# A change to a kernel

A Trainium2 kernel in Tile. Each change is traced through the code before it is run; then its result is given, and at the end why.

## The inputs

The reference program's inputs, by name, type and shape:

~~~text
L0_attn_x: float32 [8, 512, 128]
L0_attn_W_attn: float32 [128, 384]
L0_attn_W_proj: float32 [128, 128]
L0_ffn_router_w: float32 [128, 8]
L0_ffn_w1: float32 [8, 128, 512]
L0_ffn_w2: float32 [8, 512, 128]
L0_c: float32 [8, 128]
L0_wmod: float32 [128, 768]
L1_attn_w_in: float32 [128, 384]
L1_attn_w_gate: float32 [128, 256]
L1_attn_b_gate: float32 [256]
L1_attn_amplitudes: float32 [16, 21]
L1_attn_sharpness: float32 [16, 21]
L1_attn_offsets: float32 [16, 21]
L1_ffn_g1: float32 [128]
L1_ffn_Wq: float32 [128, 128]
L1_ffn_Wdkv: float32 [128, 64]
L1_ffn_Wuk: float32 [64, 128]
L1_ffn_Wuv: float32 [64, 128]
L1_ffn_Wo: float32 [128, 128]
L1_ffn_g2: float32 [128]
L1_ffn_gate_w: float32 [128, 8]
L1_ffn_w1: float32 [8, 128, 256]
L1_ffn_w2: float32 [8, 256, 128]
L1_c: float32 [8, 128]
L1_wmod: float32 [128, 768]
~~~

## The kernel

This version passes the check below. Parts that the changes do not touch are left out, as marked.

~~~python
import math
from collections import defaultdict
from itertools import chain
from contextlib import ExitStack
import concourse.bass as bass
import concourse.tile as tile
from concourse import mybir
from concourse.masks import make_identity
from concourse._compat import with_exitstack
F32 = mybir.dt.float32
F32R = mybir.dt.float32r
BF16 = mybir.dt.bfloat16
I32 = mybir.dt.int32
U32 = mybir.dt.uint32
AF = mybir.ActivationFunctionType
ALU = mybir.AluOpType
AX = mybir.AxisListType
PSUM = bass.MemoryType.PSUM
DRAM = bass.MemoryType.DRAM
B, T, D = 8, 512, 128
P = 128
NB = T // P
HS = 8
NH = 16
NL = 64
NIT = 6
NE0, F0 = 8, 512
NE1, F1 = 8, 256
CAP = B * T // NE0
LAT = 64
NK = 21
class Ring:
    def __init__(self, items):
        self.items, self.n = items, 0
        self.n_items = len(items)
    def next(self):
        t = self.items[self.n % len(self.items)]
        self.n += 1
        return t
class Slots:
    def __init__(self):
        self.due = defaultdict(list)
    def at(self, slot, fn):
        self.due[slot].append(fn)
    def run(self, slot):
        while self.due[slot]:
            self.due[slot].pop(0)()
class K:
    def __init__(self, ctx, tc, A, out):
        self.ctx, self.tc, self.nc, self.A, self.out = ctx, tc, tc.nc, A, out
    def setup(self, first=0):
        nc, tc, ctx = self.nc, self.tc, self.ctx
        self.cp = cp = ctx.enter_context(tc.tile_pool(name="cp", bufs=1))
        self.dr = dr = ctx.enter_context(tc.tile_pool(name="dr", bufs=1, space=DRAM))
        self.ident = cp.tile([P, P], F32, name="ident")
        make_identity(nc, self.ident)
        self.mhalf = cp.tile([P, NB], F32, name="mhalf")
        nc.gpsimd.memset(self.mhalf, -0.5)
        self.cmask = cp.tile([P, 4], F32, name="cmask")
# ... lines 60 to 65 left out
        self.heads = cp.tile([NH, P], F32, name="heads")
# ... lines 67 to 72 left out
        self.rank = cp.tile([P, NB, NE0], F32, name="rank")
# ... lines 74 to 76 left out
        self.modd = [dr.tile([B, 6, D], F32, name=f"modd{l}") for l in range(2)]
        self.modT = cp.tile([P, 2, 2, B], F32, name="modT")
        self.xd = [self.A["L0_attn_x"]] + [dr.tile([B, T, D], F32, name=f"x{n}d") for n in range(1, 4)] + [self.out]
    def load_x(self, pool, n, b, tag, bufs=1):
        t = pool.tile([P, NB, D], F32, tag=tag, name=f"{tag}{n}_{b}", bufs=bufs)
        self.nc.sync.dma_start(out=t, in_=self.xd[0 if n == self.first else n][b].rearrange("(i p) d -> p i d", p=P))
        return t
    def store_x(self, t, n, b):
        self.nc.sync.dma_start(out=self.xd[n][b].rearrange("(i p) d -> p i d", p=P), in_=t)
    def pmul(self, out, in_, scalar):
        self.nc.gpsimd.tensor_scalar(out, in_, scalar, 0.0, ALU.mult, ALU.add)
# ... lines 88 to 124 left out
    def load_mod_bc(self, pool, l, b, j, n=1, bufs=2):
        t = pool.tile([P, n, D], F32, tag=f"mbc{j}", name=f"mbc{l}_{b}_{j}", bufs=bufs)
        self.nc.sync.dma_start(out=t, in_=self.modd[l][b : b + 1, j : j + n, :].to_broadcast([P, n, D]))
        return t
    def norm_stats(self, pool, src, eps, rms, key):
        nc = self.nc
        st = pool.tile([P, NB, 6], F32, tag="st", name=f"st{key}")
        mv = pool.tile([P, NB, 2], F32, tag="mv", name=f"mv{key}")
# ... lines 133 to 135 left out
        r = pool.tile([P, 2, NB], F32, tag="rs", name=f"rs{key}")
        ve = pool.tile([P, NB], F32, tag="ve", name=f"ve{key}")
# ... lines 138 to 148 left out
    def normalize(self, pool, src, eps, rms, key, tag="xn", bufs=1):
        nc = self.nc
        r = self.norm_stats(pool, src, eps, rms, key)
        xn = pool.tile([P, NB, D], F32, tag=tag, name=f"{tag}{key}", bufs=bufs)
        for i in range(NB):
            if rms:
                self.pmul(xn[:, i, :], src[:, i, :], r[:, 0, i : i + 1])
            else:
                nc.gpsimd.tensor_scalar(
                    xn[:, i, :], src[:, i, :], r[:, 0, i : i + 1], r[:, 1, i : i + 1], ALU.mult, ALU.add
                )
        return xn
    def transposed(self, pool, bank, xn, scale, bias, key, tag="hT"):
        nc = self.nc
        pt = bank(f"pt{key}")
        for i in range(NB):
            nc.tensor.transpose(pt[:, i * P : i * P + P], xn[:, i, :], self.ident)
        hT = pool.tile([P, T], F32, tag=tag, name=f"{tag}{key}", bufs=1)
        nc.scalar.activation(out=hT, in_=pt, func=AF.Identity, scale=scale, bias=bias)
        return hT
    def split(self, pool, src, key, tag, scale=1.0, n=T, bufs=1):
        nc = self.nc
        hi = pool.tile([P, n], F32R, tag=tag + "h", name=f"{tag}h{key}", bufs=bufs)
        lo = pool.tile([P, n], F32R, tag=tag + "l", name=f"{tag}l{key}", bufs=bufs)
        nc.scalar.activation(out=hi, in_=src, func=AF.Copy, scale=scale)
        nc.vector.scalar_tensor_tensor(lo, src, scale, hi.bitcast(F32), ALU.mult, ALU.subtract)
        return hi, lo
    def place(self, eng, dst, parts, s, n):
        for cl, part in enumerate(parts):
            eng.dma_start(
                out=dst[32 * cl : 32 * cl + 32, :n].bitcast(F32),
                in_=part[32 * s : 32 * s + 32, :n].bitcast(F32),
            )
    def l0_attn(self, routed, tabled):
        nc, tc = self.nc, self.tc
        with ExitStack() as ctx:
            wp = ctx.enter_context(tc.tile_pool(name="a_w", bufs=1))
            dr = ctx.enter_context(tc.tile_pool(name="a_d", bufs=2, space=DRAM))
            wk = ctx.enter_context(tc.tile_pool(name="a_k", bufs=1))
            psum = ctx.enter_context(tc.tile_pool(name="a_p", bufs=1, space=PSUM))
            bank = lambda tag, bufs: lambda key: psum.tile([P, 512], F32, tag=tag, name=f"{tag}{key}", bufs=bufs)
            psF, psB, psL, psI = bank("f", 2), bank("b", 2), bank("l", 1), bank("iv", 3)
            wide = lambda key: wk.tile([P, T], F32, tag="LT", name=key, bufs=5)
# ... lines 192 to 194 left out
            wnat = wp.tile([P, 3 * D], F32, name="wnat")
            nc.sync.dma_start(out=wnat, in_=self.A["L0_attn_W_attn"])
            wpj = wp.tile([P, D], F32, name="wpj")
            nc.sync.dma_start(out=wpj, in_=self.A["L0_attn_W_proj"])
            S = [dict(n_max=False, l_max=False) for _ in range(B)]
            def norm(b):
                x = first[b] if b < 2 else self.load_x(wk, 0, b, "xi", 2)
                S[b]["xn"] = self.normalize(wk, x, 1e-5, False, f"a{b}", bufs=3)
                yield
            next(norm(0))
            next(mods[0])
            wrep = wp.tile([P, 2, 4, P], F32, name="wrep")
# ... lines 207 to 213 left out
            low = wp.tile([P, 2, 2], F32, name="low")
            part = wp.tile([P, 4], F32, name="part")
# ... lines 216 to 221 left out
            neg = wp.tile([32, 4, NL], F32, name="neg")
            nc.vector.memset(neg, 0.0)
            pick = wp.tile([32, 4], F32, name="pick")
# ... lines 225 to 228 left out
            onesbd = wp.tile([P, P], F32, name="onesbd")
# ... lines 230 to 232 left out
            qd = [dr.tile([NH, 4, HS, T], F32, name=f"aqd{i}", bufs=1) for i in range(4)]
            kd = [dr.tile([NH, 4, HS, T], F32, name=f"akd{i}", bufs=1) for i in range(2)]
            st = dict(qd=Ring(qd), kd=Ring(kd))
            q4r = Ring([wp.tile([P, 4, T], F32R, name=f"q4{i}") for i in range(2)])
            k4r = Ring([wp.tile([P, 4, T], F32R, name=f"k4{i}") for i in range(2)])
            def ring(n, shape, name, dt=F32):
                return Ring([wp.tile(shape, dt, name=f"{name}{i}") for i in range(n)])
# ... lines 240 to 243 left out
            def fill(i):
# ... lines 245 to 255 left out
                if i < 2:
# ... lines 257 to 261 left out
                    for nm, val in (("qd", 0.0), ("kd", -1.0)):
                        f = wk.tile([P, T], F32, tag="ys", name=f"fill{nm}{i}")
# ... lines 264 to 272 left out
            def prep(b):
# ... lines 274 to 284 left out
                hl = wk.tile([P, NL], F32, tag="hl", name=f"hl{b}")
                nc.vector.tensor_reduce(hl, hT.rearrange("p (l w) -> p l w", w=8), AX.X, ALU.add)
                for t, nm in enumerate("qk"):
# ... lines 288 to 293 left out
                    f = d[nm + "f"] = wk.tile([P, 4, NL], F32, tag=nm + "f", name=f"{nm}f{b}", bufs=2)
                    nc.scalar.activation(out=f, in_=p4, func=AF.Copy, scale=0.125)
                    hi = wk.tile([P, 4, NL], F32R, tag="lh", name=f"{nm}lh{b}")
                    nc.scalar.activation(out=hi, in_=p4, func=AF.Copy, scale=0.125)
                    g = wk.tile([P, 4, NL], F32R, tag="lg", name=f"{nm}lg{b}")
# ... lines 299 to 317 left out
            def fetch(b, nm, r):
                d = S[b]
                t = d[nm + "4"] = r.next()
                for h in range(2):
                    nc.sync.dma_start(
                        out=t[:, 2 * h : 2 * h + 2].bitcast(F32),
                        in_=d[nm][8 * h : 8 * h + 8].rearrange("(s c) l d t -> (c l d) s t", c=4),
                    )
                yield
            def fetch_q(b):
                return fetch(b, "q", q4r)
            def fetch_k(b):
                return fetch(b, "k", k4r)
            def n_max(b):
                d = S[b]
                MN = wk.tile([P, 8], F32, tag="MN", name=f"MN{b}")
# ... lines 334 to 345 left out
                MLN = wk.tile([P, 2, 8], F32R, tag="MLN", name=f"MLN{b}")
# ... lines 347 to 350 left out
                MNT = wk.tile([16, P], F32R, tag="MNT", name=f"MNT{b}")
# ... lines 352 to 362 left out
            def l_max(b):
                d = S[b]
                M = wk.tile([P, NB, 4, 4], F32, tag="M", name=f"M{b}")
# ... lines 366 to 383 left out
                ML = wk.tile([P, NB, 4, 2, 4], F32R, tag="ML", name=f"ML{b}")
# ... lines 385 to 392 left out
                MT = wk.tile([32, T], F32R, tag="MT", name=f"MT{b}")
                nc.scalar.copy(MT, pt[0:32, :])
                for s in range(4):
                    nc.scalar.dma_start(
                        out=d["q4"][24:32, s, :].bitcast(F32), in_=MT[8 * s : 8 * s + 8, :].bitcast(F32)
                    )
                d["l_max"] = True
                yield
            def inverse(b):
                d = S[b]
                kx = wk.tile([P, 2, 8], F32, tag="kx", name=f"kx{b}")
                ke = wk.tile([P, 8, NL], F32, tag="ke", name=f"ke{b}")
                pk = psF(f"k{b}").rearrange("p (s r m) -> p s r m", s=4, r=2)
                for s in range(4):
                    for a, r in enumerate(halves):
                        nc.tensor.matmul(pk[r, s], lhsT=d["qf"][:, s, :], rhs=kfz[:, s, a::2, :], start=True, stop=True)
                pk = pk.rearrange("p s r m -> p (s r) m")
                nc.vector.tensor_reduce(kx[:, 0, :], pk, AX.X, ALU.max)
                nc.vector.tensor_tensor(ke, pk, kx[:, 0, :].unsqueeze(2).to_broadcast([P, 8, NL]), ALU.subtract)
                nc.scalar.activation(out=ke, in_=ke, func=AF.Exp)
                yield
                nc.vector.tensor_reduce(kx[:, 1, :], ke, AX.X, ALU.add)
                nc.vector.reciprocal(kx[:, 1, :], kx[:, 1, :])
                kst = wk.tile([P, 8, NL], F32, tag="kst", name=f"kst{b}")
                nc.vector.tensor_tensor(kst, ke, kx[:, 1, :].unsqueeze(2).to_broadcast([P, 8, NL]), ALU.mult)
                yield
                pc = psF(f"cs{b}")
                nc.tensor.matmul(pc, lhsT=onesbd, rhs=kst.rearrange("p n m -> p (n m)"), start=True, stop=True)
                rd = d["rd"] = wk.tile([P, 8], F32, tag="rd", name=f"rd{b}", bufs=3)
                nc.vector.tensor_reduce(rd, pc.rearrange("p (n m) -> p n m", n=8), AX.X, ALU.max)
                nc.vector.reciprocal(rd, rd)
                kb = d["kb"] = kbr.next()
                nc.scalar.copy(kb[0:64, :, 0:64], kst[0:64])
                self.pmul(kb[64:128, :, 64:128], kst[64:128], 1.0)
                yield
                px = psF(f"x{b}").rearrange("p (n m) -> p n m", n=8)
                for n in range(8):
                    nc.tensor.matmul(px[:, n, :], lhsT=kb[:, n, :], rhs=kst[:, n, :], start=True, stop=True)
                d["S"] = []
                for h in range(2):
                    Sx = wk.tile([P, 4, 72], F32, tag=f"Si{h}", name=f"S{b}{h}", bufs=2)
                    n = slice(4 * h, 4 * h + 4)
                    nc.vector.tensor_tensor(
                        Sx[:, :, :NL], px[:, n, :], rd[:, n].unsqueeze(2).to_broadcast([P, 4, NL]), ALU.mult
                    )
                    d["S"].append(Sx)
                d["X"] = {}
                for h in range(2):
                    spread(b, h, x0r)
                yield
            def second(b):
                d = S[b]
                assert d["n_max"]
                for h in range(2):
                    NT = wk.tile([P, NB, 512], F32, tag="NT", name=f"NT{b}{h}")
                    for j in range(NB):
                        ps = psB(f"n{b}{j}{h}")
                        for s in range(2):
                            nc.tensor.matmul(
                                ps[:, 256 * s : 256 * s + 256],
                                lhsT=d["k4"][:, 2 * h + s, j * P : j * P + P],
                                rhs=d["qz"][:, 2 * h + s].rearrange("p c l -> p (c l)"),
                                start=True,
                                stop=True,
                            )
                        nc.scalar.activation(out=NT[:, j, :], in_=ps, func=AF.Exp)
                        if j % 2:
                            yield
                    pn = psB(f"nv{b}{h}")
                    for j in range(NB):
                        for q in range(4):
                            nc.tensor.matmul(
                                pn[32 * q : 32 * q + 32, :P],
                                lhsT=d["vn"][:, j, 4 * h + q, :],
                                rhs=NT[:, j, q * P : q * P + P],
                                start=(j == 0),
                                stop=(j == NB - 1),
                            )
                    nv = wk.tile([P, P], F32, tag="nv", name=f"nvs{b}{h}")
                    nc.scalar.copy(nv, pn[:, :P])
                    yield
                    pw = psB(f"w{b}{h}")
                    nc.tensor.transpose(pw[:, :P], nv, self.ident)
                    pw4 = pw[:, :P].rearrange("p (n x) -> p n x", n=4)
                    rn = wk.tile([P, 4], F32, tag="rn", name=f"rn{b}{h}")
                    nc.vector.reciprocal(rn, pw4[:, :, 16])
                    nc.vector.tensor_tensor(rn, rn, d["rd"][:, 4 * h : 4 * h + 4], ALU.mult)
                    rows = wk.tile([P, 4, HS], F32, tag="rows", name=f"rows{b}{h}")
                    for a, r in enumerate(halves):
                        nc.vector.tensor_tensor(
                            rows[r],
                            pw4[r, :, 8 * a : 8 * a + 8],
                            rn[r].unsqueeze(2).to_broadcast([64, 4, HS]),
                            ALU.mult,
                        )
                    for n in range(4):
                        nc.tensor.matmul(
                            pw[:, P + HS * n : P + HS * n + HS], lhsT=d["kb"][:, 4 * h + n, :], rhs=rows[:, n, :],
                            start=True, stop=True,
                        )
                    nc.scalar.copy(
                        d["S"][h][:, :, NL:], pw[:, P : P + 4 * HS].rearrange("p (n x) -> p n x", n=4)
                    )
                    yield
            def spread(b, h, ring=None):
                if ring:
                    S[b]["X"][h] = ring[h].next()
                X = S[b]["X"][h]
                nc.scalar.copy(X[0:64, :, 0:64], S[b]["S"][h][0:64, :, :NL])
                self.pmul(X[64:128, :, 64:128], S[b]["S"][h][64:128, :, :NL], 1.0)
            def square(b, it, h):
                d = S[b]
                Sx = d["S"][h]
                c = slice(NL, 72) if it == NIT - 1 else slice(0, 72)
                pY = pairs(psI(f"y{b}{it}{h}"))
                X = d["X"][h]
                for n in range(4):
                    nc.tensor.matmul(pY[:, n, :], lhsT=X[:, n, :], rhs=Sx[:, n, :], start=True, stop=True)
                S13 = wk.tile([P, 4, 72], F32, tag=f"s13{h}", name=f"s13{b}{it}{h}", bufs=2)
                self.pmul(S13[:, :, c], Sx[:, :, c], 3.25)
                Y = yr[h].next()
                U = wk.tile([P, 4, 72], F32, tag=f"U{h}", name=f"U{b}{it}{h}", bufs=2)
                d["it", h] = Y, U, S13, c
                def consume():
                    for a in halves:
                        nc.scalar.copy(Y[a, :, a], pY[a, :, :NL])
                    nc.vector.scalar_tensor_tensor(U[:, :, c], Sx[:, :, c], 7.0, pY[:, :, c], ALU.mult, ALU.subtract)
                    nc.vector.scalar_tensor_tensor(S13[:, :, c], pY[:, :, c], -3.75, S13[:, :, c], ALU.mult, ALU.add)
                later(1, consume)
            def update(b, it, h):
                d = S[b]
                Y, U, S13, c = d["it", h]
                pZ = pairs(psI(f"z{b}{it}{h}"))
                for n in range(4):
                    nc.tensor.matmul(pZ[:, n, c], lhsT=Y[:, n, :], rhs=U[:, n, c], start=True, stop=True)
                last = it == NIT - 1
                if last:
                    if h == 0:
                        d["z"] = zst.next()
                    z = d["z"].rearrange("p n (a d o) -> p n a d o", a=2, o=2)
                else:
                    Sn = wk.tile([P, 4, 72], F32, tag=f"S{h}", name=f"Sn{b}{it}{h}", bufs=3)
                def consume():
                    if last:
                        for a, r in enumerate(halves):
                            nc.vector.scalar_tensor_tensor(
                                z[r, 4 * h : 4 * h + 4, a, :, 0], pZ[r, :, c], 0.25, S13[r, :, c], ALU.mult, ALU.add
                            )
                        return
                    nc.vector.scalar_tensor_tensor(Sn[:, :, c], pZ[:, :, c], 0.25, S13[:, :, c], ALU.mult, ALU.add)
                    d["S"][h] = Sn
                    spread(b, h, xr)
                later(1, consume)
            def solve(b):
                for it in range(NIT):
                    for f in (square, update):
                        for h in range(2):
                            f(b, it, h)
                            yield
            def attend(b):
                d = S[b]
                assert d["l_max"]
                d["num"] = wk.tile([P, T], F32, tag="num", name=f"num{b}", bufs=2)
                d["den"] = dr.tile([NH, T], F32, tag="den", name=f"den{b}")
                for h in range(2):
                    LT = []
                    for q in range(4):
                        s, pp = 2 * h + q // 2, q % 2
                        ps = psB(f"l{b}{h}{q}")
                        nc.tensor.matmul(
                            ps,
                            lhsT=d["kz"][:, s, 2 * pp : 2 * pp + 2, :].rearrange("p c l -> p (c l)"),
                            rhs=d["q4"][:, s, :],
                            start=True,
                            stop=True,
                        )
                        LT.append(wk.tile([P, T], F32, tag="LT", name=f"LT{b}{h}{q}", bufs=5))
                        nc.scalar.activation(out=LT[q], in_=ps, func=AF.Exp)
                        if q % 2:
                            yield
                    py = psL(f"y{b}{h}")
                    for q in range(4):
                        nc.tensor.matmul(
                            py[32 * q : 32 * q + 32, :], lhsT=d["z"][:, 4 * h + q, :], rhs=LT[q], start=True, stop=True
                        )
                    ys = wk.tile([P, T], F32, tag="ys", name=f"ys{b}{h}")
                    nc.scalar.copy(ys, py)
                    nc.scalar.dma_start(out=d["num"][64 * h : 64 * h + 64, :], in_=ys[0:128:2, :])
                    nc.scalar.dma_start(out=d["den"][8 * h : 8 * h + 8, :], in_=ys[1:128:16, :])
            def finish(b):
                num, den = S[b]["num"], S[b]["den"]
                mb = self.load_mod_bc(wk, 0, b, 2, bufs=1)
                xr = self.load_x(wk, 0, b, "xr", 2)
                yield
                yield from self.divide(wk, dr, psL, num, den, b, 4)
                yield
                wg = wk.tile([P, D], F32, tag="wg", name=f"wg{b}")
                nc.vector.tensor_tensor(wg, wpj, mb[:, 0, :], ALU.mult)
                po = psL(f"o{b}")
                for i in range(NB):
                    nc.tensor.matmul(po[:, i * P : i * P + P], lhsT=num[:, i * P : i * P + P], rhs=wg, start=True, stop=True)
                nc.vector.tensor_tensor(xr, xr, po.rearrange("p (i d) -> p i d", i=NB), ALU.add)
                self.store_x(xr, 1, b)
                S[b]["x1"] = xr
                yield
            def route(b):
                if routed:
                    yield from self.route(b, S[b]["x1"], wk, psL, wk.tile([P, T], F32, tag="ys", name=f"hTr{b}"))
            PERIOD, LEAD = 29, 14
            AHEAD = (
                (norm, -46, 1),
                (prep, -35, 1.5),
                (fetch_k, -26, 1),
                (inverse, -25, 1.5),
                (n_max, -24, 1),
                (second, -13, 1),
            )
            AFTER = (
                (fetch_q, 44, 1),
                (l_max, 47, 0.5),
                (attend, 55, 0.5),
                (finish, 62, 1.5),
                (route, 92, 2),
            )
            start = [max(0, PERIOD * b - LEAD) for b in range(B)]
            def solving(b, k):
                if b == 0:
                    return k if k < PERIOD - LEAD else 2 * k - (PERIOD - LEAD) + 1
                if b == B - 1 and 2 * k > PERIOD:
                    return start[b] + k + PERIOD // 2
                return start[b] + 2 * k
            delay = [1] + [0] * (B - 2) + [-13]
            def drive(gen, when):
                def step(k):
                    if next(gen, self) is not self:
                        later(int(when(k + 1)) - self.slot, lambda: step(k + 1))
                slots.at(int(when(0)), lambda: step(0))
            def every(slot, n):
                return lambda k: slot + k * n
            drive(norm(1), every(-45, 1))
            drive(fill(0), every(-44, 0.5))
            drive(mods[0], every(-24, 1))
            drive(mods[1], every(-22, 1))
            drive(fill(1), every(-22, 1))
            drive(fill(2), every(0, 1))
            if tabled:
                drive(self.tisa_table(wide), every(-14, 1))
            if routed:
                self.router(wide)
            for b in range(B):
                drive(solve(b), lambda k, b=b: solving(b, k))
                for part, at, n in AHEAD:
                    if part is not norm or b > 1:
                        drive(part(b), every(start[b] + at, n))
                for part, at, n in AFTER:
                    drive(part(b), every(PERIOD * b - LEAD + delay[b] + at, n))
            for self.slot in range(-2 * PERIOD, PERIOD * (B + 4)):
                slots.run(self.slot)
    @staticmethod
    def beside(*gens):
        gens = list(gens)
        while gens:
            for g in list(gens):
                try:
                    next(g)
                except StopIteration:
                    gens.remove(g)
            yield
    def router(self, wide=None):
        nc, cp, dr = self.nc, self.cp, self.dr
        self.ebuf = dr.tile([NE0 * CAP, D], F32, name="ebuf")
        self.eout = dr.tile([NE0 * CAP, D], F32, name="eout")
        self.rw = cp.tile([P, NE0], F32, name="rw")
        nc.sync.dma_start(out=self.rw, in_=self.A["L0_ffn_router_w"])
        self.tri = cp.tile([P, P], BF16, name="tri")
        trif = wide("trif")[:, :P]
        nc.gpsimd.memset(trif, 1.0)
        nc.gpsimd.affine_select(
            out=trif, in_=trif, pattern=[[1, P]], compare_op=ALU.is_gt, fill=0.0, base=0, channel_multiplier=-1
        )
        nc.vector.tensor_copy(self.tri, trif)
        self.one = cp.tile([P, P], BF16, name="one")
        nc.vector.memset(self.one, 1.0)
        self.carry = cp.tile([P, B + 1, NE0], F32, name="carry")
        nc.vector.memset(self.carry[:, 0, :], 0.0)
        self.slotg = cp.tile([P, B, NB], I32, name="slotg")
        self.gk = cp.tile([P, B, NB], F32, name="gk")
        z = wide("zfill")
        nc.vector.memset(z, 0.0)
        for k in range(8):
            nc.scalar.dma_start(out=self.ebuf[512 * k : 512 * k + 512, :].rearrange("(p r) d -> p (r d)", p=P), in_=z)
    def route(self, b, x, wk, bank, hT):
        nc = self.nc
        SL = NE0 * CAP
        bc8 = lambda ap: ap.unsqueeze(2).to_broadcast([P, NB, NE0])
        mb = self.load_mod_bc(wk, 0, b, 3, 2, bufs=1)
        st = wk.tile([P, NB, 6], F32, tag="st", name=f"str{b}")
        mv = wk.tile([P, NB, 2], F32, tag="mvr", name=f"mvr{b}")
        for i in range(NB):
            nc.vector.bn_stats(st[:, i, :], x[:, i, :])
            nc.vector.bn_aggr(mv[:, i, :], st[:, i, :])
        r = wk.tile([P, NB], F32, tag="rr", name=f"rr{b}")
        nc.gpsimd.tensor_scalar(r, mv[:, :, 1], 1e-5, None, ALU.add)
        nc.gpsimd.tensor_tensor(r, r, self.mhalf, ALU.pow)
        yield
        h = wk.tile([P, NB, D], F32, tag="xn", name=f"h{b}", bufs=3)
        for i in range(NB):
            nc.vector.scalar_tensor_tensor(h[:, i, :], x[:, i, :], mv[:, i, 0:1], mb[:, 1, :], ALU.subtract, ALU.mult)
            nc.vector.scalar_tensor_tensor(h[:, i, :], h[:, i, :], r[:, i : i + 1], mb[:, 0, :], ALU.mult, ALU.add)
        yield
        pt = bank(f"rt{b}")
        for i in range(NB):
            nc.tensor.transpose(pt[:, i * P : i * P + P], h[:, i, :], self.ident)
        nc.scalar.copy(hT, pt)
        yield
        pl = bank(f"rl{b}")
        for i in range(NB):
            nc.tensor.matmul(
                pl[:, NE0 * i : NE0 * i + NE0], lhsT=hT[:, i * P : i * P + P], rhs=self.rw, start=True, stop=True
            )
        l = pl[:, : NB * NE0].rearrange("p (i e) -> p i e", i=NB)
        t = wk.tile([P, 4, NB], F32, tag="rt", name=f"rt{b}")
        q = wk.tile([P, 3, NB, NE0], F32, tag="rq", name=f"rq{b}")
        nc.vector.tensor_reduce(t[:, 0, :], l, AX.X, ALU.max)
        nc.vector.tensor_tensor(q[:, 0], l, bc8(t[:, 0, :]), ALU.subtract)
        nc.scalar.activation(out=q[:, 1], in_=q[:, 0], func=AF.Exp)
        nc.vector.tensor_scalar(q[:, 2], q[:, 0], 0.0, None, ALU.is_ge)
        nc.vector.tensor_tensor(q[:, 2], q[:, 2], self.rank, ALU.mult)
        nc.vector.tensor_reduce(t[:, 2, :], q[:, 2], AX.X, ALU.max)
        oh = wk.tile([P, NB, NE0], BF16, tag="oh", name=f"oh{b}")
        nc.vector.tensor_tensor(oh, q[:, 2], bc8(t[:, 2, :]), ALU.is_equal)
        nc.vector.tensor_reduce(t[:, 1, :], q[:, 1], AX.X, ALU.add)
        nc.vector.reciprocal(t[:, 1, :], t[:, 1, :])
        yield
        pp = bank(f"rp{b}")
        pos = pp[:, : NB * NE0].rearrange("p (i e) -> p i e", i=NB)
        tot = pp[:, NB * NE0 : NB * NE0 + NE0]
        for i in range(NB):
            nc.tensor.matmul(pos[:, i, :], lhsT=self.tri, rhs=oh[:, i, :], start=True, stop=(i == 0))
            for k in range(i):
                nc.tensor.matmul(pos[:, i, :], lhsT=self.one, rhs=oh[:, k, :], start=False, stop=(k == i - 1))
        for i in range(NB):
            nc.tensor.matmul(tot, lhsT=self.one, rhs=oh[:, i, :], start=(i == 0), stop=(i == NB - 1))
        nc.vector.tensor_tensor(q[:, 0], pos, self.carry[:, b : b + 1, :].to_broadcast([P, NB, NE0]), ALU.add)
        nc.vector.tensor_tensor(self.carry[:, b + 1, :], tot, self.carry[:, b, :], ALU.add)
        nc.vector.tensor_tensor(q[:, 0], q[:, 0], oh, ALU.mult)
        nc.vector.tensor_reduce(t[:, 0, :], q[:, 0], AX.X, ALU.add)
        nc.vector.tensor_scalar(t[:, 3, :], t[:, 0, :], float(CAP), None, ALU.is_lt)
        nc.vector.tensor_scalar(t[:, 2, :], t[:, 2, :], -float(CAP), float(NE0 * CAP), ALU.mult, ALU.add)
        g = wk.tile([P, 2, NB], F32, tag="rg", name=f"rg{b}")
        nc.vector.scalar_tensor_tensor(g[:, 0, :], t[:, 0, :], float(CAP - 1), t[:, 2, :], ALU.min, ALU.add)
        nc.vector.tensor_scalar(g[:, 1, :], t[:, 3, :], -float(2 * SL), float(2 * SL), ALU.mult, ALU.add)
        nc.vector.tensor_tensor(g[:, 1, :], g[:, 0, :], g[:, 1, :], ALU.add)
        slots = wk.tile([P, NB], I32, tag="slots", name=f"slots{b}", bufs=2)
        nc.vector.tensor_copy(slots, g[:, 1, :])
        nc.vector.tensor_copy(self.slotg[:, b, :], g[:, 0, :])
        nc.vector.tensor_tensor(self.gk[:, b, :], t[:, 1, :], t[:, 3, :], ALU.mult)
        yield
        for i in range(NB):
            nc.gpsimd.indirect_dma_start(
                out=self.ebuf,
                out_offset=bass.IndirectOffsetOnAxis(ap=slots[:, i : i + 1], axis=0),
                in_=h[:, i, :],
                in_offset=None,
                bounds_check=SL - 1,
                oob_is_err=False,
            )
            yield
    def experts(self, routed, beside):
        nc, tc = self.nc, self.tc
        with ExitStack() as ctx:
            wk = ctx.enter_context(tc.tile_pool(name="b_k", bufs=2))
            psum = ctx.enter_context(tc.tile_pool(name="b_p", bufs=2, space=PSUM))
            bank = lambda tag: lambda key: psum.tile([P, 512], F32, tag=tag, name=f"{tag}{key}")
            psT, psH, psO = bank("t"), bank("h"), bank("o")
            if not routed:
                self.router(lambda key: wk.tile([P, T], F32, tag="wide", name=key))
                for b in range(B):
                    x = self.load_x(wk, 1, b, "xi", 2)
                    for _ in self.route(b, x, wk, psT, wk.tile([P, T], F32, tag="hT", name=f"hTr{b}")):
                        pass
            w1, w2 = [], []
            for e in range(NE0):
                w1.append(wk.tile([P, F0], F32, tag="ew1", name=f"ew1{e}", bufs=3))
                w2.append(wk.tile([P, F0 // P, D], F32, tag="ew2", name=f"ew2{e}", bufs=3))
                nc.scalar.dma_start(out=w1[e], in_=self.A["L0_ffn_w1"][e])
                nc.scalar.dma_start(out=w2[e], in_=self.A["L0_ffn_w2"][e].rearrange("(f p) d -> p f d", p=P))
            for e in range(NE0):
                rows = slice(CAP * e, CAP * e + CAP)
                xe = wk.tile([P, NB, D], F32, tag="xe", name=f"xe{e}")
                nc.sync.dma_start(out=xe, in_=self.ebuf[rows, :].rearrange("(i p) d -> p i d", p=P))
                beside(e)
                pt = psT(f"e{e}")
                for i in range(NB):
                    nc.tensor.transpose(pt[:, i * P : i * P + P], xe[:, i, :], self.ident)
                xT = wk.tile([P, CAP], F32, tag="xT", name=f"xT{e}")
                nc.vector.tensor_copy(xT, pt)
                hid = wk.tile([P, F0 // P, CAP], F32, tag="hid", name=f"hid{e}")
                for f in range(F0 // P):
                    ph = psH(f"{e}{f}")
                    nc.tensor.matmul(ph, lhsT=w1[e][:, f * P : f * P + P], rhs=xT, start=True, stop=True)
                    nc.scalar.activation(out=hid[:, f, :], in_=ph, func=AF.Gelu_apprx_tanh)
                po = psO(f"{e}")
                for i in range(NB):
                    for f in range(F0 // P):
                        nc.tensor.matmul(
                            po[:, i * P : i * P + P],
                            lhsT=hid[:, f, i * P : i * P + P],
                            rhs=w2[e][:, f, :],
                            start=(f == 0),
                            stop=(f == F0 // P - 1),
                        )
                oe = wk.tile([P, NB, D], F32, tag="oe", name=f"oe{e}")
                nc.vector.tensor_copy(oe, po.rearrange("p (i d) -> p i d", i=NB))
                nc.sync.dma_start(out=self.eout[rows, :].rearrange("(i p) d -> p i d", p=P), in_=oe)
    def combine(self, b, wk, xr):
        nc = self.nc
        mb = self.load_mod_bc(wk, 0, b, 5, bufs=1)
        y = wk.tile([P, T], F32, tag="hR", name=f"y{b}").rearrange("p (i d) -> p i d", i=NB)
        for i in range(NB):
            nc.gpsimd.indirect_dma_start(
                out=y[:, i, :],
                out_offset=None,
                in_=self.eout,
                in_offset=bass.IndirectOffsetOnAxis(ap=self.slotg[:, b, i : i + 1], axis=0),
            )
            yield
# ... lines 820 to 827 left out
    def l1(self, phases):
        with ExitStack() as ctx:
            mp = ctx.enter_context(self.tc.tile_pool(name="m_w", bufs=1))
            dm = ctx.enter_context(self.tc.tile_pool(name="m_d", bufs=1, space=DRAM))
            self.moe_in = [dict() for _ in range(B)]
            self.attentions(mp, dm, phases)
            if "D" in phases:
                self.moe(mp)
    def attentions(self, mp, dm, phases):
        nc, tc, A = self.nc, self.tc, self.A
        with ExitStack() as ctx:
            wp = ctx.enter_context(tc.tile_pool(name="c_w", bufs=1))
            dr = ctx.enter_context(tc.tile_pool(name="c_d", bufs=2, space=DRAM))
            layers = []
            isq = 1.0 / math.sqrt(HS)
            def load(name, shape, src, eng=nc.sync, pool=wp):
                t = pool.tile(shape, F32, name=name)
                eng.dma_start(out=t, in_=src)
                return t
            st = self.stacks(wp, dr, 4, 4)
            v4r = self.value_ring(wp, 3)
            if "C" in phases:
                bias = wp.tile([P, NH, 7 * P], F32, name="tbias")
                if "A" not in phases:
                    with tc.tile_pool(name="tb", bufs=1) as sp:
                        for _ in self.tisa_table(lambda key: sp.tile([P, T], F32, name=key)):
# ... lines 854 to 858 left out
            wk = ctx.enter_context(tc.tile_pool(name="c_k", bufs=1))
            psum = ctx.enter_context(tc.tile_pool(name="c_p", bufs=1, space=PSUM))
            bank = lambda tag, bufs: lambda key: psum.tile([P, 512], F32, tag=tag, name=f"{tag}{key}", bufs=bufs)
            psP, psS, psZ, psA = bank("p", 1), bank("s", 3), bank("z", 3), bank("a", 1)
            slots = Slots()
            def weighted(d, n, s, j, E, lo=0):
                if j == 0:
                    d["pa"] = psA(f"{n}")
                for c in range(4):
                    h = 4 * s + c
                    nc.tensor.matmul(
                        d["pa"][32 * c : 32 * c + 32, lo:],
                        lhsT=d["v4"][:, j, 32 * (h // 2) + 2 * (h % 2) :][:, :32],
                        rhs=E[:, c, lo:],
                        start=(j == 0),
                        stop=(j == NB - 1),
                    )
            def junk(n, t, c=0):
                return wk.tile([P, T], BF16, tag="junk", name=f"junk{n}_{t}_{c}", bufs=2)
            def new_e(d, n, s, j):
                d["E", s, j] = wk.tile([P, 4, T], F32, tag="E", name=f"E{n}_{j}", bufs=4)
                return d["E", s, j]
            def tisa():
# ... lines 882 to 885 left out
                one1 = wp.tile([1, P], F32, name="one1")
                nc.vector.memset(one1, 1.0)
                flip = wp.tile([P, P], F32, name="flip")
# ... lines 889 to 893 left out
                S = [dict() for _ in range(B)]
                def norm(b):
                    x = self.load_x(wk, 1 if "B" in phases else 2, b, "xi", 2)
                    if "B" in phases:
                        yield from self.combine(b, wk, x)
                    S[b]["xn"] = self.normalize(wk, x, 1e-5, False, f"c{b}", bufs=2)
                    yield
                def prep(b):
# ... lines 902 to 910 left out
                    hR = wk.tile([P, T], F32, tag="hR", name=f"hR{b}")
# ... lines 912 to 927 left out
                def score(b, s, t, n, g):
                    d = S[b]
                    i, c = divmod(t, 4)
                    if t == 0:
                        d["M", s] = wk.tile([P, NB, 4], F32, tag="M", name=f"M{n}", bufs=2)
                    q4, kz = d[s]
                    ps = psS(f"{n}_{t}")
                    nc.tensor.matmul(ps, lhsT=q4[:, i * P : i * P + P], rhs=kz[:, c, :], start=True, stop=True)
                    slots.at(g + 1, lambda: self.max_of_sum(
                        junk(n, t), ps, bias[:, 4 * s + c, i * P : i * P + T], d["M", s][:, i, c : c + 1]
                    ))
                def weight(b, s, t, n, g):
# ... lines 940 to 942 left out
                    E = d["E", s, j] if c else new_e(d, n, s, j)
# ... lines 944 to 956 left out
                def finish(b):
# ... lines 958 to 963 left out
                    hga = wk.tile([P, D], F32, tag="hga", name=f"hga{b}")
                    nc.vector.tensor_scalar(hga, mb[:, 0, :], 0.5, None, ALU.mult)
                    for h in range(2):
# ... lines 967 to 974 left out
                        tg = wk.tile([P, 2, D], F32, tag="tg", name=f"tg{b}{h}", bufs=2)
# ... lines 976 to 981 left out
                    yield
                return dict(S=S, norm=norm, prep=prep, score=score, weight=weight, finish=finish, ns=16, nw=16)
            def mla():
                wq = load("wq", [P, D], A["L1_ffn_Wq"])
# ... lines 986 to 993 left out
                mask = wp.tile([P, T], F32, name="maskq")
# ... lines 995 to 999 left out
                S = self.moe_in
                scored = [(i, c, T // (P * (i + 1))) for i in range(NB) for c in range(0, 4, T // (P * (i + 1)))]
                summed = [(j, c, 1 + j // 2) for j in range(NB) for c in range(0, 4, 1 + j // 2)]
                def norm(b):
# ... lines 1004 to 1007 left out
                    h = wk.tile([P, NB, D], F32, tag="h", name=f"hd{b}", bufs=1)
# ... lines 1009 to 1011 left out
                    d["h"] = dm.tile([P, NB, D], F32, name=f"hdd{b}")
# ... lines 1013 to 1015 left out
                def prep(b):
# ... lines 1017 to 1026 left out
                    cT = wk.tile([P, T], F32, tag="hR", name=f"cT{b}")[:LAT]
# ... lines 1028 to 1041 left out
                def score(b, s, t, n, g):
                    d = S[b]
                    i, c0, w = scored[t]
                    if t == 0:
                        d["M", s] = wk.tile([P, NB, 4], F32, tag="M", name=f"M{n}", bufs=2)
# ... lines 1047 to 1056 left out
                    def consume():
                        for c in range(w):
                            self.max_of_sum(
                                junk(n, t, c)[:, :m], ps[:, c * m : c * m + m], mask[:, T - m :],
                                d["M", s][:, i, c0 + c : c0 + c + 1],
                            )
                    slots.at(g + 1, consume)
                def weight(b, s, t, n, g):
# ... lines 1065 to 1069 left out
                    E = d["E", s, j] if c0 else new_e(d, n, s, j)
# ... lines 1071 to 1084 left out
                def finish(b):
                    d = S[b]
                    xr = self.load_x(wk, 3, b, "xr", 1)
                    h = wk.tile([P, NB, D], F32, tag="h2", name=f"h2{b}")
                    nc.sync.dma_start(out=h, in_=d.pop("h"))
                    gb = d["gb"] = mp.tile([P, D], F32, name=f"gb{b}")
# ... lines 1091 to 1105 left out
                    d["base"] = dm.tile([P, NB, D], F32, name=f"base{b}")
# ... lines 1107 to 1110 left out
                    mT = wk.tile([P, T], F32, tag="mT", name=f"mT{b}")
                    nc.scalar.activation(out=mT, in_=pt, func=AF.Copy, scale=g2)
                    d["mT"] = dm.tile([P, T], F32, name=f"mTd{b}")
# ... lines 1114 to 1120 left out
                    q = wk.tile([P, 4, NB, NE1], F32, tag="tq", name=f"tq{b}")
                    t = wk.tile([P, 3, NB], F32, tag="tt", name=f"tt{b}")
# ... lines 1123 to 1138 left out
                    comb = d["comb"] = mp.tile([P, NB, NE1], F32, name=f"comb{b}")
# ... lines 1140 to 1143 left out
                return dict(
                    S=S, norm=norm, prep=prep, score=score, weight=weight, finish=finish, ns=len(scored), nw=len(summed)
                )
            layers = [make() for ph, make in (("C", tisa), ("D", mla)) if ph in phases]
            N = 4 * B * len(layers)
            def at(n):
                l, r = divmod(n, 4 * B)
                return layers[l], *divmod(r, 4)
            def stack(n):
                L, b, s = at(n)
                L["S"][b][s] = self.stack(st, L["S"][b]["q"], L["S"][b]["k"], s)
            def top(n):
                L, b, s = at(n)
                d = L["S"][b]
                self.maxima(wk, psZ, d.pop(("M", s)), d[s][0], f"{n}")
            def gather(n):
                L, b, s = at(n)
                d = L["S"][b]
                if s == 0:
                    d["num"] = wk.tile([P, T], F32, tag="num", name=f"num{n}", bufs=2)
                    d["den"] = dr.tile([NH, T], F32, tag="den", name=f"den{n}")
                self.gather_heads(wk, d["pa"], d["num"], d["den"], s, f"{n}")
# ... lines 1166 to 1174 left out
            for n in range(N + 3):
                width = max(at(n)[0]["ns"] if n < N else 0, at(n - 2)[0]["nw"] if 2 <= n < N + 2 else 0, 11)
                for t in range(width):
# ... lines 1178 to 1181 left out
                    if t == 9 and n % 4 == 2 and n >= 6:
                        L, b = batches[n // 4 - 1]
                        aft = chain(aft, L["finish"](b))
                    if t == 6 and n + 1 < N:
                        stack(n + 1)
# ... lines 1187 to 1206 left out
    def moe(self, mp):
        nc, tc = self.nc, self.tc
        with ExitStack() as ctx:
            wp = ctx.enter_context(tc.tile_pool(name="e_w", bufs=1))
            wk = ctx.enter_context(tc.tile_pool(name="e_k", bufs=2))
            psum = ctx.enter_context(tc.tile_pool(name="e_p", bufs=2, space=PSUM))
            bank = lambda tag, bufs: lambda key: psum.tile([P, 512], F32, tag=tag, name=f"{tag}{key}", bufs=bufs)
            psH, psO = bank("h", 4), bank("o", 3)
            mw1 = wp.tile([P, NE1, F1], F32, name="mw1")
            nc.scalar.dma_start(out=mw1, in_=self.A["L1_ffn_w1"].rearrange("e d f -> d e f"))
            mw2 = wp.tile([P, NE1 * 2, D], F32, name="mw2")
            nc.scalar.dma_start(out=mw2, in_=self.A["L1_ffn_w2"].rearrange("e (g p) d -> p (e g) d", p=P))
            w1 = [wp.tile([P, NE1, F1], F32R, name=f"mw1{k}") for k in "hl"]
            nc.scalar.copy(w1[0], mw1)
            nc.vector.tensor_tensor(w1[1], mw1, w1[0].bitcast(F32), ALU.subtract)
            for b in range(B):
                d = self.moe_in[b]
                mT = wk.tile([P, T], F32, tag="mT", name=f"mTe{b}")
                nc.sync.dma_start(out=mT, in_=d["mT"])
                base = wk.tile([P, NB, D], F32, tag="base", name=f"basee{b}")
                nc.sync.dma_start(out=base, in_=d["base"])
                hi, lo = self.split(wk, mT, f"m{b}", "m", bufs=2)
                acc = wk.tile([P, NB, D], F32, tag="acc", name=f"acc{b}")
                for e in range(NE1):
                    hid = wk.tile([P, 2, T], F32, tag="hid", name=f"hid{b}{e}", bufs=3)
# ... lines 1232 to 1257 left out
    def tisa_table(self, wide):
        nc = self.nc
        self.td = td = self.dr.tile([NH, 8 * P], F32, name="td")
# ... lines 1261 to 1293 left out
    def tisa_bias(self, bias, heads):
        for h in heads:
            self.nc.sync.dma_start(
                out=bias[:, h, :], in_=bass.AP(tensor=self.td.tensor, offset=self.td[h, 0:1].offset, ap=[[1, P], [1, 7 * P]])
            )
    def stacks(self, wp, dr, nq, nk):
        nc = self.nc
        q = [wp.tile([P, T], F32R, name=f"sq{i}") for i in range(nq)]
        kz = [wp.tile([P, 4, T], F32R, name=f"skz{i}") for i in range(nk)]
# ... lines 1303 to 1306 left out
        qd = [dr.tile([NH, 4, HS, T], F32, name=f"sqd{i}", bufs=1) for i in range(2)]
        kd = [dr.tile([NH, 3, HS, T], F32, name=f"skd{i}", bufs=1) for i in range(2)]
# ... lines 1309 to 1312 left out
    def put_parts(self, st, nm, parts):
        t = st[nm + "d"].next()
        for l, part in enumerate(parts):
            self.nc.sync.dma_start(out=t[:, l], in_=part.bitcast(F32))
        return t
    def stack(self, st, qd, kd, s):
        nc = self.nc
        q4, kz = st["q"].next(), st["kz"].next()
        nc.sync.dma_start(out=q4.bitcast(F32), in_=qd[4 * s : 4 * s + 4].rearrange("h l d t -> (h l d) t"))
        for c in range(4):
            nc.sync.dma_start(
                out=kz[32 * c : 32 * c + 24, c, :].bitcast(F32), in_=kd[4 * s + c].rearrange("l d t -> (l d) t")
            )
        return q4, kz
    def maxima(self, wk, bank, M, q4, key):
        nc = self.nc
        ML = wk.tile([P, NB, 2, 4], F32R, tag="ML", name=f"ML{key}", bufs=2)
        nc.vector.tensor_copy(ML[:, :, 0, :], M)
        nc.vector.tensor_tensor(ML[:, :, 1, :], M, ML[:, :, 0, :].bitcast(F32), ALU.subtract)
        pt = bank(f"m{key}")
        for i in range(NB):
            nc.tensor.transpose(pt[0:8, i * P : i * P + P], ML[:, i].rearrange("p h c -> p (h c)").bitcast(F32), self.ident)
        MT = wk.tile([8, T], F32R, tag="MT", name=f"MT{key}", bufs=2)
        nc.scalar.copy(MT, pt[0:8, :])
        for l in range(2):
            nc.scalar.dma_start(out=q4[24 + l : P : 32].bitcast(F32), in_=MT[4 * l : 4 * l + 4].bitcast(F32))
    def max_of_sum(self, out, in0, in1, top):
        self.nc.vector.tensor_tensor_reduce(
            out=out, in0=in0, in1=in1, scale=1.0, scalar=-3.0e38, op0=ALU.add, op1=ALU.max, accum_out=top
        )
    def value_ring(self, wp, n):
        nc = self.nc
        r = []
        for i in range(n):
            t = wp.tile([P, NB, 16 * NH + 32], F32, name=f"v4{i}")
            nc.gpsimd.memset(t, 1.0)
            r.append(t)
        return Ring(r)
    def put_values(self, ring, pv):
        v4 = ring.next()
        self.nc.scalar.copy(
            v4[:, :, : 16 * NH].rearrange("p j (g d a o) -> p j g d a o", d=HS, a=2, o=2)[:, :, :, :, :, 0],
            pv.rearrange("p (j g a d) -> p j g d a", j=NB, g=NH // 2, a=2),
        )
        return v4
    def gather_heads(self, wk, pa, num, den, s, key):
        nc = self.nc
        av = wk.tile([P, T], F32, tag="av", name=f"av{key}", bufs=1)
        nc.scalar.copy(av, pa)
        nc.scalar.dma_start(out=num[32 * s : 32 * s + 32, :], in_=av[0:P:4, :])
        nc.scalar.dma_start(out=den[4 * s : 4 * s + 4, :], in_=av[1:P:32, :])
    def divide(self, pool, dr, bank, num, den, key, lag=2):
        nc = self.nc
        r = pool.tile([P, 64], F32, tag="rc", name=f"rc{key}")
# ... lines 1367 to 1370 left out
        rec = dr.tile([NH, T], F32, tag="rec", name=f"rec{key}")
        nc.sync.dma_start(out=rec.rearrange("h (c x) -> (h c) x", x=64), in_=r)
        yield
        rs = pool.tile([NH, T], F32, tag="rb", name=f"rb{key}", bufs=1)
# ... lines 1375 to 1380 left out
    def pipeline(self, stages, n=B):
        steps = [1] * len(stages)
        for t in range(n + len(stages) - 1):
            live = {k: [st(t - k), 0] for k, st in enumerate(stages) if 0 <= t - k < n}
            while live:
                k = min(live, key=lambda k: ((live[k][1] + 1) / steps[k], -k))
                try:
                    next(live[k][0])
                    live[k][1] += 1
                except StopIteration:
                    steps[k] = live[k][1] + 1
                    del live[k]
    def dump_x(self, n):
        with self.tc.tile_pool(name="dump", bufs=2) as p:
            for b in range(B):
                self.store_x(self.load_x(p, n, b, "dump", 2), 4, b)
@with_exitstack
def adaln_kernel(ctx: ExitStack, tc: tile.TileContext, A, out, phases="ABCD"):
    k = K(ctx, tc, A, out)
    k.setup("ABCD".index(phases[0]))
    if "A" not in phases:
        with tc.tile_pool(name="mods", bufs=5) as sp, tc.tile_pool(name="modp", bufs=2, space=PSUM) as pp:
            for l in range(2):
                for _ in k.modulation(
                    l,
                    lambda key: sp.tile([P, 512], F32, tag="m", name=key),
                    lambda key: pp.tile([P, 512], F32, tag="m", name=key),
# ... lines 1408 to 1412 left out
    if "B" in phases and not attn:
        k.experts("A" in phases, lambda e: None)
        with tc.tile_pool(name="comb", bufs=2) as wk:
# ... lines 1416 to 1422 left out
_INS = [
# ... lines 1424 to 1428 left out
_OUTS = [((8, 512, 128), "float32")]
def kernel(**inputs):
# ... lines 1431 to 1437 left out
    for name in _INS:
        a = _np.ascontiguousarray(inputs[name])
        arrays[f"in_{name}_dram"] = a
        args[name] = nc.dram_tensor(f"in_{name}_dram", a.shape, _mybir.dt.from_np(a.dtype), kind="ExternalInput").ap()
    o = nc.dram_tensor("out_0_dram", _OUTS[0][0], F32, kind="ExternalOutput").ap()
# ... lines 1443 to 1447 left out
~~~

## The check

Each version is built for the chip and then run in the instruction-level simulator with its race detector on. The run must end, and the outputs must be finite and agree with the reference within bounds. A version can fail by a data race, a semaphore race, a deadlock, NaN or inf, wrong values, a read of memory that it has not written, or a refusal by the build. The simulator fills memory that was never written with NaN and refuses most reads of bytes that still belong to an earlier tile. Tile gives a tile its slot at its first write; tiles of one tag take their slots in the order in which the code first writes them, while other ready work may be reordered; a deadlock over slots is found when the kernel is built. The race detector takes semaphore waits and drains, with what follows from them, as order. Queue order serves between TensorE's matmuls and transposes, except in the row-tile case below; on another engine it does not order a compute instruction's write after an earlier compute instruction's read, whatever the distance. It also counts as data races, when nothing orders them, two engines on one PSUM bank and 32-partition quadrant, reads included; two matmuls from different row tiles of one tiling mode into one bank and quadrant; and two Pool instructions in which different Q7 cores both read or both write the same 16 partitions, the cores being counted from each operand's start partition. A wait on an engine's compute instruction covers its earlier compute instructions. Most reads of SBUF or PSUM bytes last written under another tensor's name are refused, padding included.

## Change 1, to the kernel above

~~~diff
--- before.py
+++ after.py
@@ -598,7 +598,7 @@
             def route(b):
                 if routed:
                     yield from self.route(b, S[b]["x1"], wk, psL, wk.tile([P, T], F32, tag="ys", name=f"hTr{b}"))
-            PERIOD, LEAD = 29, 14
+            PERIOD, LEAD = 26, 13
             AHEAD = (
                 (norm, -46, 1),
                 (prep, -35, 1.5),
~~~

### Trace

1. One hunk: `PERIOD, LEAD = 29, 14` becomes `26, 13`. It moves `start`, `solving`, the slots of AHEAD and AFTER, and the range of the final slot loop. Touched by timing only: rings (`q4r`, `k4r`, `qd`, `kd`, `yr`, `xr`), PSUM tags `f`, `b`, `l`, `iv`, and pool tags such as `ys`, `LT`, `xn`. No shape or operand changes.

2. Numbers. `start = max(0, 26b - 13)` gives 0, 13, 39, 65, 91, 117, 143, 169. The loop covers slots -52 to 311. The earliest printed drive is `norm(1)` at -45; `route(7)` begins at 169+92-13 = 248, so no step falls outside the range.

3. Does `solve` still get its operands in order? A middle batch steps every 2 slots, and `later(1, consume)` lands between steps. Batch 0 takes slots 0 to 12, then 14 to 34. Batch 7 has k=13 at start+26, k=14 at start+27, k=23 at start+36; its last consume is slot 206 and `attend(7)` begins at 169-13+55 = 211. `z` exists in time.

4. Period 26 gives batches 1 and 2 the same parity, so both solvers allocate from `iv` in one slot. Two banks are open, consumed in the next slot, and the next pair comes a slot after that. `psI` has 3 buffers, which is enough. `yr` and `xr` have unprinted sizes (lines 240 to 243), as do `kz` and `qz`; `fill` and `prep` are partly left out too. Whether `kz` of batch b survives `prep(b+3)` cannot be settled here.

5. Next the single-buffer tags. `ys` is made by `wk.tile([P, T], F32, tag="ys", ...)` with the pool's `bufs=1`. Users: `fill`, `attend` (`ys{b}{h}`), and `route`, whose `hT` is `hTr{b}`. `psL = bank("l", 1)` is also single, used by `py`, `finish`, and `route`'s `rt`, `rl`, `rp`. The two tags are coupled: `nc.scalar.copy(ys, py)` needs an `l` bank and a `ys` slot together.

6. Chunks of `route`: 0 is statistics; 1 writes `h`; 2 does `pt = bank(f"rt{b}")` and `nc.scalar.copy(hT, pt)`; 3 does `pl = bank(f"rl{b}")` and reads `hT` as `lhsT`. They run at 92, 94, 96, 98 past 26b - 13 + delay. So `hTr` is live from 96 to 98. Chunks of `attend` at half a slot: 55, 55, 56, 56, 57; `ys` for h=0 is in chunk 2 (56), for h=1 in chunk 4 (57).

7. Do these windows meet for a middle batch? Modulo 26, `ys` falls at 4 and 5, `hTr` at 18 to 20. Separate.

8. The last batch has `delay[7] = -13`. `attend(7)` runs at 211, 211, 212, 212, 213. `route(5)`: 117+92 = 209, then 211, 213, 215. Both have a chunk in slot 213, with `hTr5` live until 215. With the old constants, `attend(7)` ran from 231 to 233 and `route(5)` chunks 2 and 3 at 227 and 229: apart.

9. Order inside slot 213. `step` appends the next chunk when the current one runs. `route(5)` chunk 1 runs in slot 211 and appends chunk 2 to `due[213]`. `attend(7)` chunk 3 runs in slot 212 and appends chunk 4 afterwards. `due[slot].pop(0)` takes the oldest, so `route(5)` chunk 2 goes first.

10. Code order is then: `rt5` written, `hTr5` written from it; `py` for (7,1) written; `ys71` written from it; in slot 215 `rl5` written by matmuls that read `hTr5`. Slots go out in first-write order per tag. `ys71` needs `hTr5` released, which needs the `rl5` matmuls. `rl5` needs the one `l` bank after `py71`, and `py71` is released only by the copy into `ys71`. That is a closed cycle: `ys71` → `hTr5` → `rl5` → `py71` → `ys71`.

11. Could reordering escape? The tag order is fixed by the code in both `ys` and `l`, so no schedule of other ready work breaks it. It needs `routed` true; the call is in the left-out part of `adaln_kernel`, but `k.experts("A" in phases, ...)` with the default "ABCD" points to routing inside this phase.

12. Weighing: the possible stale `kz` is unproven and would show only in a run. The slot cycle follows from printed lines and is met while the kernel is built, before any value exists. The forecast is a deadlock over slots of `ys` and `l`.

Verdict before the run: it deadlocks (chance of passing: 4 in 100).

### Result

The version deadlocked.

~~~text
DeadlockException: Deadlock detected!
Tile wg7_6114 (needed by I-6115, InstTensorTensor from kernel.py::590) is waiting for a slot of tag 'wg' of pool 'a_k' (bufs=1); all of that tag's slots are held by wg6_6083.
Tile mbc0_7_3_6207 (needed by I-6208, InstDMACopy from kernel.py::127) is waiting for a slot of tag 'mbc3' of pool 'a_k' (bufs=1); all of that tag's slots are held by mbc0_6_3_6124.
Tile lrl5_6030 (needed by I-6031, InstMatmult from kernel.py::710) is waiting for a slot of tag 'l' of pool 'a_p' (bufs=1); all of that tag's slots are held by ly71_6021.
Tile ys71_6026 (needed by I-6027, InstTensorCopy from kernel.py::579) is waiting for a slot of tag 'ys' of pool 'a_k' (bufs=1); all of that tag's slots are held by hTr5_5942.
If the tiles on a line above must be live at the same time, raise bufs= for their tag or give some of them another tag.
  line 1443, in kernel: with _tile.TileContext(nc, schedule_with_timeline_sim=True) as tc:
~~~

## Trying a fix

Steps 8 to 10 found it: `ys71` waits for `hTr5`, and `lrl5` waits for `ly71`; the `wg7` and `mbc0_7_3` lines are likely knock-on. The unchanged -13 in `delay` needs -7, which keeps the old 45 slots between batches 5 and 7.

~~~diff
--- before.py
+++ after.py
@@ -622,5 +622,5 @@
                     return start[b] + k + PERIOD // 2
                 return start[b] + 2 * k
-            delay = [1] + [0] * (B - 2) + [-13]
+            delay = [1] + [0] * (B - 2) + [-7]
             def drive(gen, when):
                 def step(k):
~~~

`attend(7)` now begins in slot 217; `ys70` falls in slot 218 and `ys71` in 219, after `rl5` has read `hTr5` in 215. `hTr6` comes in 239 and `route(7)` begins in 254, inside the range. No tile is added. The remaining risk is the unprinted ring behind `kz`: `prep(b+3)` starts at 26b+30, while `attend(b)` still reads `kz` until 26b+43. That fault would show as wrong values. Chance of passing: 66 in 100.

The patched version produced NaN or inf.

~~~text
NonfiniteError: akd1_173 has 32768 nan elements, 25%
~~~

### A second try, on top of the first

The first fault is gone; one it hid shows. `akd1` is `kd[1]`. Half of it, read by one DMA of `fetch`, has 131072 elements; 32768 are one of four parts, likely the part that `fill(1)` writes. `fetch_k(1)` moved from slot -11 to 13-26 = -13, while `fill(1)` still starts at -22, so the read likely precedes the fill. `start[1]` moved by 2 and `start[2]` by 5; their fills are moved alike. The same slip threatens `kz`: its ring, likely of three, lets `prep(b+3)` overwrite `kz` from likely 26b+36, its fifth chunk, while `attend(b)` reads until 26b+43. `fetch_q`, `l_max` and `attend` go 8 slots earlier, and batch 0 loses its delay, so that the last read comes in 26b+35.

~~~diff
--- before.py
+++ after.py
@@ -609,7 +609,7 @@
             )
             AFTER = (
-                (fetch_q, 44, 1),
-                (l_max, 47, 0.5),
-                (attend, 55, 0.5),
+                (fetch_q, 36, 1),
+                (l_max, 39, 0.5),
+                (attend, 47, 0.5),
                 (finish, 62, 1.5),
                 (route, 92, 2),
@@ -622,5 +622,5 @@
                     return start[b] + k + PERIOD // 2
                 return start[b] + 2 * k
-            delay = [1] + [0] * (B - 2) + [-7]
+            delay = [0] * (B - 1) + [-7]
             def drive(gen, when):
                 def step(k):
@@ -634,6 +634,6 @@
             drive(mods[0], every(-24, 1))
             drive(mods[1], every(-22, 1))
-            drive(fill(1), every(-22, 1))
-            drive(fill(2), every(0, 1))
+            drive(fill(1), every(-24, 1))
+            drive(fill(2), every(-5, 1))
             if tabled:
                 drive(self.tisa_table(wide), every(-14, 1))
~~~

The fills regain their distance to `fetch_k(1)` and `prep(2)`. Batch 0 gets its halves of `z` in slots 33 and 35 and reads them in 35 and 36; a middle batch has both by 26b+34. `attend(7)` now ends in 211, before `hTr5` in 213, so the closed cycle stays away. The risk is in the left-out chunks of `prep` and the ring sizes: another tile overwritten too early would give wrong values. Chance of passing: 66 in 100.

The patched version passed the check.

The run confirms that the six edited lines pass together. Of them only the -7 in `delay` was run by itself, in the first try, where it removed the deadlock; the patched version was not run on a chip. The first try called the ring behind `kz` the remaining risk, but its run met another fault, in `akd1`. It cures the deadlock and keeps `PERIOD, LEAD = 26, 13`, but `finish(7)` and `route(7)` start 6 slots later than with `delay` at -13. The placing of the `kd` fill, the `kz` ring of three and its rewrite in `prep`'s fifth chunk are guesses at left-out lines.

## Why change 1 failed

Tiles of one tag take slots in the order of first writes in the code, as the check's statement says; with one slot each in `ys` and `l`, that order can close on itself. Before the change, `route(5)` had read `hTr5` by slot 229 and `attend(7)` began in 231, so the use of `hTr5` and `attend(7)` shared no slot.

The second fault falls under the check's rule that memory never written holds NaN. The slot loop fixes the order in which the code emits a write and a read, and a read emitted ahead of the write has nothing to wait for. `fill(1)` starts at a fixed slot, while `fetch_k(1)` follows `start[1]`. At the old period, that put `fetch_k(1)` 11 slots after the start of `fill(1)`; the change left 9. Which chunk of `fill(1)` feeds `kd[1]` stands in left-out lines, so that it fell inside those two slots is likely, not shown.

The trace in hindsight. The forecast was right, by the cause the message reports. The deciding steps 8, 9 and 10 hold.

Step 11 left open whether `routed` is true; the message settles that it is, since it shows `hTr5` in tag `ys` of pool `a_k`. The trace did not compare the fixed starts of `fill(1)` and `fill(2)` with the moved `start`; the NaN appeared once the version built. Step 4's doubt about `kz` surviving `prep(b+3)` stays open for the unpatched spacing: the first try's run ended in NaN and names only `akd1`, and the patched version, which passed with period 26, had already moved the reads earlier.

To carry over. When the period of a slot-driven software pipeline changes, recompute the slots of the batch with a special `delay` against earlier batches, not just middle ones, and move the starts that are written as fixed slots along with their consumers. Wherever two generators share two tags whose slots can all be held, as with a single buffer, check whether one holds the first while needing the second and the other the reverse.
